# A change to a kernel

A Trainium2 kernel in raw Bass. Each change is traced through the code before it is run; then its result is given, and at the end why.

## The inputs

From the reference program:

~~~python
kernel_name = 'mk_adaln_d1_jaxref_r4_19ba95'
~~~

The reference program's inputs, by name, type and shape:

~~~text
L0_attn_u: float32 [2, 2048, 512]
L0_attn_W_in: float32 [2320, 512]
L0_attn_W_conv: float32 [1280, 1, 4]
L0_attn_b_conv: float32 [1280]
L0_attn_dt_bias: float32 [16]
L0_attn_A_log: float32 [16]
L0_attn_Dp: float32 [16]
L0_attn_norm_w: float32 [1024]
L0_attn_W_out: float32 [512, 1024]
L0_ffn_wq_gate: int32 [1408, 512]
L0_ffn_s_gate: float32 [1408]
L0_ffn_wq_up: int32 [1408, 512]
L0_ffn_s_up: float32 [1408]
L0_ffn_wq_down: int32 [512, 1408]
L0_ffn_s_down: float32 [512]
L0_c: float32 [2, 512]
L0_wmod: float32 [512, 3072]
~~~

## The kernel

This version passes the check below. Parts that the changes do not touch are left out, as marked.

~~~python
from contextlib import ExitStack
import concourse.bass as bass
from concourse import mybir
F32 = mybir.dt.float32
FR = mybir.dt.float32r
I32 = mybir.dt.int32
ALU = mybir.AluOpType
ACT = mybir.ActivationFunctionType
AX_X = mybir.AxisListType.X
P = 128
EPS = 1e-5
FLOOR = 0.25
# ... lines 13 to 16 left out
def before(n):
    return n - 1
def after(n):
    return n + 1
def wait(eng, sem, n, per, c):
    v = count(n, per, c)
    if v > 0:
        eng.wait_ge(sem, v)
# ... lines 25 to 28 left out
def column_halves(nc, out, lhsT, rhs):
    for i in (0, P // 2):
        s = slice(i, i + P // 2)
        mm = nc.tensor.matmul(out[s, :], lhsT[:, s], rhs, start=True, stop=True, tile_position=(0, i))
# ... lines 33 to 35 left out
class Setup:
    ROWS = 3
    GROUP = 32
    def __init__(self, nc, T, A, sem):
        self.nc, self.T, self.A = nc, T, A
        KD = T.D // P
        Z, X0 = T.DI - T.ZQ, T.DI + T.H
        self.c_in, self.param_in, self.row_in, self.wout_in = (
            sem(s) for s in ("c_in", "param_in", "row_in", "wout_in"))
        self.mod_in = [[sem(f"mod_in{s}_{half}") for half in range(2)] for s in range(6)]
        self.silu_c_done, self.mod_done, self.mod_read, self.cols_done, self.cols_read = (
            sem(s) for s in ("silu_c_done", "mod_done", "mod_read", "cols_done", "cols_read"))
        self.gate_step, self.spread_done, self.rows_done, self.rows_read = (
# ... lines 49 to 55 stand in the diff
        block = lambda t, k, n: t[:, 0:k * n].rearrange("p (k n) -> p k n", n=n)
        self.stage = [(block(flat(A.siluz), KD, T.ZQ + T.H), 0, KD, Z, X0),
                      (block(flat(A.raw), KD, 5 * P), 0, KD, X0, X0 + 5 * P),
                      (block(flat(A.xc[1]), KD, 5 * P), 0, KD, X0 + 5 * P, X0 + 10 * P),
                      (block(A.S[0], 2, 4 * P), 0, 2, 0, 4 * P),
# ... lines 61 to 68 left out
        self.mod_rows = [flat(A.zdt[1])[:, 0:T.D], A.XD[:, 0:T.D]]
# ... lines 70 to 77 stand in the diff
        T, A = self.T, self.A
        r = 0
        for src in (T.bconv, T.normw, T.sgate_in, T.sup_in, T.sdown):
# ... lines 81 to 88 left out
    def sync(self, sp, load_x):
        nc, T, A = self.nc, self.T, self.A
        KF = len(self.wo_stage)
# ... lines 92 to 107 left out
        for s in range(2, 6):
            if s in (2, 4):
                sp.wait_ge(self.mod_done, s - 1)
            elif s == 3:
                sp.wait_ge(self.win_low, 1)
                sp.wait_ge(self.param_turned, 1)
            else:
# ... lines 115 to 126 stand in the diff
        nc.gpsimd.memset(A.Btok[:], 0.0).then_inc(self.wide_cleared, 1)
# ... lines 128 to 147 left out
        A = self.A
# ... lines 149 to 158 left out
        nc, A = self.nc, self.A
# ... lines 160 to 169 left out
    def exp_A(self, act):
        act.wait_ge(self.row_in, 16 * self.ROWS)
        self.nc.scalar.activation(self.A.negA[:], self.A.negA[:], ACT.Exp).then_inc(self.a_done, 1)
# ... lines 173 to 191 stand in the diff
        self.nc.vector.scalar_tensor_tensor(A.Wolo[:, k, :], w, A.normw[:, k:k + 1],
                                            A.Wohi[:, k, :].bitcast(F32), ALU.mult, ALU.subtract) \
            .then_inc(self.wout_low, 1)
    def read_params(self, dve):
        nc, T, A = self.nc, self.T, self.A
# ... lines 197 to 215 left out
        nc, A = self.nc, self.A
# ... lines 217 to 241 left out
        T, A = self.T, self.A
        self.nc.vector.tensor_tensor(T.gate2c[:], T.gate2c[:], A.sdown.unsqueeze(2).broadcast_to([P, T.D // P, 2]),
                                     ALU.mult).then_inc(self.gate_step, 1)
    def tensor(self, pe, transpose_ln):
        pe.wait_ge(self.silu_c_done, 1)
        self.section(pe, 0)
        self.section(pe, 1)
        pe.wait_ge(self.const_step, 6)
        self.turn_cols(pe, 0)
        transpose_ln()
        self.turn_cols(pe, 1)
        pe.wait_ge(self.win_low, 1)
    def section(self, pe, s):
        KD = self.T.D // P
# ... lines 256 to 265 left out
        A = self.A
# ... lines 267 to 277 left out
    def turn_params(self, pe):
        T, A = self.T, self.A
# ... lines 280 to 283 left out
        for k in range(4):
            mm = self.nc.tensor.transpose(self.turned[:, r + k * m:r + (k + 1) * m], w[:, k, :], A.ident[0:m, 0:m])
        mm.then_inc(self.param_turned, 1)
    def gate_rows(self, pe):
        A = self.A
        for b in range(2):
            pe.wait_ge(self.spread_done, b + 1)
            pe.wait_ge(self.mod_read, 5 + b)
            for k in range(self.T.D // P):
                mm = self.nc.tensor.matmul(A.psum[5 + b][:, k * P:(k + 1) * P], A.gsp[b][:, k, :], A.ident[:],
                                           start=True, stop=True)
            mm.then_inc(self.rows_done, 1)
# ... lines 296 to 309 stand in the diff
    sem = lambda name: ctx.enter_context(nc.semaphore(name))
    setup = Setup(nc, T, A, sem)
    resid_in, cs_out = sem("resid_in"), sem("cs_out")
    wq_in, wq_out, widened, measured, top_step = (
        sem(s) for s in ("wq_in", "wq_out", "widened", "measured", "top_step"))
    ghi_done, glo_done = sem("ghi_done"), sem("glo_done")
    x_in, x1_out = ([sem(f"{s}{c}") for c in range(NC)] for s in ("x_in", "x1_out"))
    cs_in = [sem(f"cs_in{f}") for f in range(2)]
# ... lines 318 to 323 stand in the diff
    stats_step, normed, split, softplus_step, sums_step = (
        sem(s) for s in ("stats_step", "normed", "split", "softplus_step", "sums_step"))
    conv_even, conv_odd = sem("conv_even"), sem("conv_odd")
    tail_step, diff_done, G_masked, M_done, Xdec_done = (
        sem(s) for s in ("tail_step", "diff_done", "G_masked", "M_done", "Xdec_done"))
    yoff_read, ydiag_read, S_step = sem("yoff_read"), sem("ydiag_read"), sem("S_step")
    rstd_step, XD_done, y_summed, gate_z, gated, rs_step, out_step = (
        sem(s) for s in ("rstd_step", "XD_done", "y_summed", "gate_z", "gated", "rs_step", "out_step"))
    accs, tps = A.psum[0:2], A.psum[2:4]
    small, yoff, ydiag, state = A.psum[4:8]
    x_d, x1_d = T.x, T.x1
    hT = (A.hThi, A.hTlo)
    h32 = A.XD[:, :].rearrange("p (k t) -> p k t", k=KD)
# ... lines 337 to 375 stand in the diff
        return 4 * NC * u + k - 2 * min(u, 2) - (min(k, 2) if u < 2 else 0) - (4 if u == N - 1 else 0)
# ... lines 377 to 388 left out
    def has_own(n):
        return n != N
    NWQ = T.wq.shape[0] // P
    EXTRA = (6, 11)
    assert NWQ == 2 * N + 1
    def wq_chunk(n, s):
        return 2 * n + s + sum(n >= e for e in EXTRA)
    def wq_rows(t, q):
        return t[q * P:(q + 1) * P, :]
    def has_before(n):
        return n != 0
# ... lines 400 to 410 left out
    def _(sp):
        def rows(t, b, n, c):
# ... lines 413 to 420 stand in the diff
                sp.dma_start(A.xl[c][:], rows(x_d, b, n, c) if n != N else rows(x1_d, 0, 0, c)) \
# ... lines 422 to 424 left out
        def load_wq(n, s):
            q = wq_chunk(n, s)
            wait(sp, measured, q, 1, 0)
            wait(sp, wq_out, q, 16, 0)
            sp.dma_start(A.wst[:].bitcast(I32), wq_rows(T.wq, q)).then_inc(wq_in, 16)
        def store_wq(n, s):
            q = wq_chunk(n, s)
            wait(sp, widened, q, 1, 1)
            sp.dma_start(wq_rows(T.wf, q), A.wst[:]).then_inc(wq_out, 16)
        def load_resid(u, b, c):
            if c:
                wait(sp, x1_out[0], u, 16, 16)
# ... lines 437 to 446 stand in the diff
            if n in EXTRA:
                load_wq(n, -1)
# ... lines 449 to 454 left out
                    spread_sums(sp, u, 1, f)
# ... lines 456 to 462 stand in the diff
                sp.dma_start(T.cs_d.rearrange("c h l -> (c h) l"), A.csT[:]).then_inc(cs_out, 16)
                wait(sp, cs_out, n, 16, 16)
                if n == 0:
# ... lines 466 to 471 stand in the diff
                load_resid(u, b, 1)
            if has_own(n):
                if n != N - 1:
                    load_wq(n, 1)
                    store_wq(n, 1)
                else:
                    a_wait(sp, a_filled, n, ("z", 3), 1)
                    sp.wait_ge(wq_out, NWQ * 16)
                    ff.load_weights(sp)
# ... lines 481 to 487 stand in the diff
# ... lines 488 to 491 left out
    def _(pool):
# ... lines 493 to 501 left out
        def rstd_next(n):
            if n != N:
                rstd(after(n))
# ... lines 505 to 511 stand in the diff
            nc.gpsimd.tensor_tensor(A.XD[:].rearrange("p (h d) -> p h d", h=H),
# ... lines 513 to 532 stand in the diff
            if bef:
# ... lines 534 to 544 stand in the diff
    @block.scalar
# ... lines 546 to 552 stand in the diff
                    k = 2 * j + q
                    last = nc.scalar.activation(h32[:, k, :], ps[:, q * SC:(q + 1) * SC], ACT.Identity,
                                                bias=T.modc[:, 2 * (n == N), k, b:b + 1],
                                                scale=T.modc[:, 2 * (n == N) + 1, k, b:b + 1])
                last.then_inc(t_emptied, 1)
        def widen(n, s):
            wait(act, wq_in, wq_chunk(n, s), 16, 16)
            nc.scalar.activation(A.wst[:], A.wst[:].bitcast(I32), ACT.Copy, bias=-ZERO_POINT) \
                .then_inc(widened, 1)
        def measure(n, s):
            q = wq_chunk(n, s)
            wait(act, wq_out, q, 16, 16)
            nc.scalar.activation(A.wst[:], A.wst[:], ACT.Square, accum_out=A.wsq[:, q:q + 1]).then_inc(measured, 1)
# ... lines 566 to 568 left out
        def measure_second(n):
            if n != N - 1:
                measure(n, 1)
# ... lines 572 to 574 left out
        def widen_second(n):
            if n != N - 1:
                widen(n, 1)
# ... lines 578 to 598 left out
        def evac_zdt(n, b, c):
            ps = a_wait(act, a_filled, n, ("zdt", c), 1)
            if c == 0:
                wait(act, gated, before(n), NC, 0)
                wait(act, softplus_step, before(n), SP_STEPS, 0)
            nc.scalar.activation(A.zdt[b][:, c, :], ps[:, 0:ZQ + H], ACT.Copy).then_inc(a_emptied, 1)
        def silu_q(n, b):
            a_wait(act, a_emptied, n, ("zdt", 1), 1)
            z = A.zdt[b][:, :, 0:ZQ]
# ... lines 608 to 614 stand in the diff
                    wait_for(act, Xdec_done, Xdec_count(u, c))
# ... lines 616 to 638 stand in the diff
# ... lines 639 to 641 left out
        def exp_decay(u, c, f):
# ... lines 643 to 651 left out
            nc.scalar.activation(x, x, ACT.Exp, scale=-1.0).then_inc(decay_done, 1)
# ... lines 653 to 655 left out
        def square(u, c):
# ... lines 657 to 667 stand in the diff
# ... lines 668 to 692 left out
            silu_tile(n, b, 5)
            evac_tile(n, b, 8)
            setup.read_mod(act, 5)
# ... lines 696 to 702 stand in the diff
            measure(n, 0)
            evac_ln(after(n), 1 - b, n)
            silu_tile(n, b, 8)
            setup.read_gate_row(act, 0)
            setup.read_gate_row(act, 1)
# ... lines 708 to 714 stand in the diff
            exp_sums(n)
            measure_second(n)
        def turn(n, b):
            u = before(n)
            own, bef, nxt = has_own(n), has_before(n), has_next(n)
# ... lines 720 to 751 left out
            if own:
# ... lines 753 to 755 left out
# ... lines 756 to 767 stand in the diff
# ... lines 768 to 773 left out
            if bef:
                evac_g(n, u, 1, 0)
                evac_g(n, u, 1, 1)
# ... lines 777 to 784 stand in the diff
            if nxt:
                evac_ln(after(n), 1 - b, n)
            if own:
                silu_z(n, 3)
# ... lines 789 to 796 stand in the diff
                exp_decay(n, 0, 1)
        def drain():
# ... lines 799 to 811 left out
# ... lines 812 to 830 stand in the diff
    @block.vector
    def _(dve):
# ... lines 833 to 840 left out
        def norm(n, turn_n, c):
            wait(dve, rstd_step, n, 2 * NC, 2 * c + 2)
# ... lines 843 to 849 stand in the diff
# ... lines 850 to 934 left out
        def heads(x, f):
            return x[:, f * W:(f + 1) * W].rearrange("p (h d) -> p h d", h=HH)
# ... lines 937 to 943 stand in the diff
            o = 2 * NC * H + c * H
            nc.vector.tensor_tensor(A.X[:].rearrange("p (h d) -> p h d", h=H),
                                    A.X[:].rearrange("p (h d) -> p h d", h=H),
                                    A.e3[:, o:o + H].unsqueeze(2).broadcast_to([P, H, HD]),
# ... lines 948 to 956 stand in the diff
# ... lines 957 to 989 left out
        def read_state(u, b, c, f):
# ... lines 991 to 994 left out
            if fresh(u, c):
                nc.vector.tensor_copy(s, state[:, 0:W]).then_inc(S_step, 1)
            else:
                wait_for(dve, S_step, S_count(u, 4 * c + 2))
# ... lines 999 to 1009 stand in the diff
# ... lines 1010 to 1017 left out
        def first():
# ... lines 1019 to 1087 left out
            setup.wout_lo(dve, 3)
            setup.wout_lo(dve, 4)
# ... lines 1090 to 1095 stand in the diff
            if bef:
# ... lines 1097 to 1189 left out
                stats(after(n), 1)
# ... lines 1191 to 1196 stand in the diff
            if own:
# ... lines 1198 to 1211 left out
                split_h(after(n), n, 1)
# ... lines 1213 to 1218 stand in the diff
            mask_G(u)
# ... lines 1220 to 1248 left out
            ff.hidden(dve, 0, 6)
# ... lines 1250 to 1255 stand in the diff
            ff.norm(dve, 1, 1)
# ... lines 1257 to 1263 stand in the diff
    @block.tensor
# ... lines 1265 to 1271 stand in the diff
                    for q in range(2):
                        k = 2 * j + q
                        mm = nc.tensor.transpose(ps[:, q * SC + c * P:q * SC + (c + 1) * P],
                                                 A.xl[c][:, k * P:(k + 1) * P], A.ident[:])
                mm.then_inc(t_filled, 1)
        def product(out, pairs, parts):
            last = len(pairs) * len(parts) - 1
            i = 0
            for wp, ap in parts:
                for lhs, rhs in pairs:
                    mm = nc.tensor.matmul(out, lhs(wp, ap), rhs(wp, ap), start=(i == 0), stop=(i == last))
# ... lines 1283 to 1316 left out
        def cumulate(n):
# ... lines 1318 to 1322 left out
            mm = nc.tensor.matmul(small[0:NC * H, 2 * P:3 * P], a, A.triu[:], start=True, stop=True)
# ... lines 1324 to 1329 left out
        def transpose_x(n, u, b, c):
# ... lines 1331 to 1344 stand in the diff
                return
            s = slice(c * P, (c + 1) * P)
            wait(pe, silu_done, u, MX, MX)
# ... lines 1348 to 1350 left out
            else:
                wait_for(pe, S_step, S_count(before(u), 0))
            nc.tensor.matmul(yoff[:, 0:W], A.xc[1 - b][:, MX - 1, s], A.S[1 - b][:, f * W:(f + 1) * W],
# ... lines 1354 to 1360 stand in the diff
                pe.wait_ge(setup.rows_read, 2)
            if ps is state:
# ... lines 1363 to 1368 stand in the diff
                                   A.X[:, g * HD:(g + 1) * HD])
            mm.then_inc(ydiag_done, 1)
        def states(n, u, c, f):
# ... lines 1372 to 1378 stand in the diff
                wait(pe, ydiag_read, u, 2 * NC, 2 * c + 2)
                wait_for(pe, S_step, S_count(u, 4 * c))
            nc.tensor.matmul(state[:, 0:W], A.Btok[:], A.X[:, f * W:(f + 1) * W],
# ... lines 1382 to 1411 stand in the diff
                    for k in halves[f]:
                        nc.tensor.matmul(ps[:], A.gThi[:, k, :], Wo[w][:, k, :], start=(k == 0 and w == 0), stop=False)
# ... lines 1414 to 1424 stand in the diff
            project_zdt(n, 1)
            setup.turn_params(pe)
            pe.wait_ge(setup.win_low, 2)
# ... lines 1428 to 1522 left out
        def drain(project):
            n, u, b = N, N - 1, 0
# ... lines 1525 to 1533 stand in the diff
# ... lines 1534 to 1558 left out
# ... lines 1559 to 1565 stand in the diff
    HID_GROUPS = ((0, 1), (1, 3), (3, 7), (7, 11))
    DOWN_GROUPS = ((0, 5), (5, 11))
    def __init__(self, nc, T, B, sem):
        self.nc, self.T, self.B = nc, T, B
        self.KD, self.KH = T.D // P, T.HID // P
        self.N = len(self.TURNS)
        self.NC = [size // P for _, _, size in self.TURNS]
        self.first = [sum(self.NC[:t]) for t in range(self.N + 1)]
        self.uses = [[sum(n > c for n in self.NC[:t]) for c in range(4)] for t in range(self.N + 1)]
        self.resid_in = sem("ff_resid_in")
        self.x_in, self.out_sent = ([sem(f"{s}{c}") for c in range(4)] for s in ("ff_x_in", "ff_out_sent"))
        self.t_filled, self.t_emptied = sem("ff_t_filled"), sem("ff_t_emptied")
# ... lines 1578 to 1587 left out
        self.row_banks, self.tps, self.downs = (bank[1], bank[4]), (bank[2], bank[5]), (bank[6], bank[7])
# ... lines 1589 to 1592 left out
    def hidden_tile(self, t, part, m):
        B, KH = self.B, self.KH
# ... lines 1595 to 1598 left out
        b, start, _ = self.TURNS[t]
        return tensor[b][start + c * P:start + (c + 1) * P, :]
    def load_weights(self, sp):
        T, B = self.T, self.B
# ... lines 1603 to 1617 left out
        B, T = self.B, self.T
# ... lines 1619 to 1658 left out
    def evac_ln(self, act, t, tiles):
        T, B, KD = self.T, self.B, self.KD
        b, _, size = self.TURNS[t]
# ... lines 1662 to 1668 left out
    def scalar(self, act):
        KD = self.KD
# ... lines 1671 to 1778 left out
    def tensor(self, pe, drain, last_bank_free):
        pe.wait_ge(self.flag_step, 2)
        wide = pe.value_load(self.B.flag[0:1, 0:1], min_val=0, max_val=1)
        with pe.If(wide == 0):
            self.program(pe, FR, drain, last_bank_free)
        with pe.Else():
            self.program(pe, F32, drain, last_bank_free)
# ... lines 1786 to 1833 left out
def adaln_block(nc, T):
    T.D, T.DI, T.CD, T.H, T.HD, T.S, T.HID = 512, 1024, 1280, 16, 64, 2048, 1408
    T.NIN = T.DI + T.CD + T.H
    T.SC, T.SC2 = 256, 512
    T.ZQ = 256
    KD, KI, MX, KH = T.D // P, T.DI // P, T.CD // P, T.HID // P
    NC = T.SC // P
    T.x1 = nc.dram_tensor("x1_scratch", [2, T.S, T.D], F32, kind="Internal").ap()
    T.wf = nc.dram_tensor("widened_scratch", list(T.wq.shape), F32, kind="Internal").ap()
    T.cs_d = nc.dram_tensor("sums_scratch", [NC, T.H, P], F32, kind="Internal").ap()
    with ExitStack() as outer:
        def sb(ctx, name, shape, dt=F32):
            return ctx.enter_context(nc.sbuf_tensor(name, shape, dt))
        psum = [outer.enter_context(nc.psum_tensor(f"bank{i}", [P, 512], F32)) for i in range(8)]
        T.modc = sb(outer, "modc", [P, 4, KD, 2])
        T.neg_half = sb(outer, "neg_half", [P, 1])
        T.gate2c, T.wtop = sb(outer, "gate2_cols", [P, KD, 2]), sb(outer, "wtop", [P, 1])
        T.params = sb(outer, "params", [P, MX + KI + 2 * KH + KD])
        T.sgate, T.sup = T.params[:, MX + KI:MX + KI + KH], T.params[:, MX + KI + KH:MX + KI + 2 * KH]
# ... lines 1853 to 1856 left out
        T.gate_row = [sb(outer, f"gate_row{b}", [P, T.D]) for b in range(2)]
        with ExitStack() as ctx:
            A = Tensors()
            A.psum, A.ident = psum, ident
            A.Whi, A.Wlo = sb(ctx, "W_in_high", [P, KD, T.NIN], FR), sb(ctx, "W_in_low", [P, KD, T.NIN], FR)
            A.raw = sb(ctx, "conv_in", [P, MX, 3 + T.SC])
            xc0, S0 = sb(ctx, "xBC0", [P, MX, T.SC]), sb(ctx, "state0", [P, T.DI])
            zdt0 = sb(ctx, "z_dt0", [P, NC, T.ZQ + T.H])
# ... lines 1865 to 1873 stand in the diff
            A.gate1c = sb(ctx, "gate1_cols", [P, KD, 2])
            A.gtmp = [sb(ctx, f"gate_sign{i}", [P, KD, 2]) for i in range(2)]
# ... lines 1876 to 1882 stand in the diff
            A.tail = [sb(ctx, f"conv_tail{b}", [P, MX, 3]) for b in range(2)]
            A.xc = [xc0, sb(ctx, "xBC1", [P, MX, T.SC])]
            A.siluz = sb(ctx, "silu_z", [P, NC, T.DI - T.ZQ])
            A.zdt = [zdt0, sb(ctx, "z_dt1", [P, NC, T.ZQ + T.H])]
# ... lines 1887 to 1893 left out
# ... lines 1894 to 1901 stand in the diff
# ... lines 1902 to 1935 left out
    T = Tensors()
    T.x = put("x", inputs["L0_attn_u"])
# ... lines 1938 to 1940 left out
    T.winT = put("W_inT", np.concatenate([w_in[:, :di], w_in[:, -h:], w_in[:, di:-h]], axis=1))
    T.woutT = put("W_outT", np.asarray(inputs["L0_attn_W_out"]).T)
    T.wconv = put("W_conv", inputs["L0_attn_W_conv"])
    T.bconv = put("b_conv", inputs["L0_attn_b_conv"])
    T.dtb = put("dt_bias_in", inputs["L0_attn_dt_bias"])
    T.alog = put("A_log", inputs["L0_attn_A_log"])
    T.Dp = put("Dp", inputs["L0_attn_Dp"])
    T.normw = put("norm_w", inputs["L0_attn_norm_w"])
    wq = [np.ascontiguousarray(np.asarray(inputs[f"L0_ffn_wq_{w}"]).T).reshape(-1, 512) for w in ("gate", "up", "down")]
    T.wq = put("wqT", np.concatenate(wq, axis=0))
    T.sgate_in = put("s_gate", inputs["L0_ffn_s_gate"])
    T.sup_in = put("s_up", inputs["L0_ffn_s_up"])
    T.sdown = put("s_down", inputs["L0_ffn_s_down"])
    T.cT = put("cT_in", np.asarray(inputs["L0_c"]).T)
    T.wmod = put("w_mod", inputs["L0_wmod"])
    T.out = nc.dram_tensor("out", inputs["L0_attn_u"].shape, F32, kind="ExternalOutput").ap()
# ... lines 1957 to 1959 left out
~~~

## The check

Each version is built for the chip and then run in the instruction-level simulator with its race detector on. The run must end, and the outputs must be finite and agree with the reference within bounds. A version can fail by a data race, a semaphore race, a deadlock, NaN or inf, wrong values, a read of memory that it has not written, or a refusal by the build. The simulator fills memory that was never written with NaN and refuses most reads of bytes that still belong to an earlier tile.

## Change 1, to the kernel above

~~~diff
--- before.py
+++ after.py
@@ -49,7 +49,7 @@
             sem(s) for s in ("gate_step", "spread_done", "rows_done", "rows_read"))
         self.param_turned, self.param_read = sem("param_turned"), sem("param_read")
         self.win_high, self.win_low, self.const_step = sem("win_high"), sem("win_low"), sem("const_step")
-        self.a_done, self.a_ready, self.wout_scaled = sem("a_done"), sem("a_ready"), sem("wout_scaled")
+        self.a_done, self.a_ready = sem("a_done"), sem("a_ready")
         self.wout_high, self.wout_low = sem("wout_high"), sem("wout_low")
         self.wide_cleared, self.pick_done = sem("wide_cleared"), sem("pick_done")
         flat = lambda t: t[:, :, :].rearrange("p a b -> p (a b)")
@@ -70,8 +70,7 @@
         self.wide_c = A.Btok[:].rearrange("p (k j) -> p k j", k=KD)
         self.cols = [A.psum[7][:, 2 * KD * s:2 * KD * (s + 1)].rearrange("p (k b) -> p k b", b=2) for s in range(6)]
         self.gates = {2: A.gate1c, 5: T.gate2c}
-        self.wo_stage = [A.ob[:], A.xr[:], A.S[0][:, 0:T.D], A.S[1][:, 0:T.D], A.S[1][:, T.D:2 * T.D],
-                         A.yt[:, 0:T.D], A.yt[:, T.D:2 * T.D]]
+        self.wo_stage = [A.wst[:], A.xr[:]] + [t[:, h * T.D:(h + 1) * T.D] for t in (A.S[0], A.S[1], A.yt) for h in range(2)]
         self.prow, self.wrow = flat(A.Gm)[:, 0:P], A.X[:, 0:4 * P]
         self.turned = A.psum[4]
     def load_params(self, act):
@@ -115,12 +114,9 @@
                 sp.wait_ge(self.win_low, 3)
             section(s)
         for k in range(KF):
-            if k in (2, 3):
-                sp.wait_ge(self.win_low, k + 2)
-            elif k == 5:
-                sp.wait_ge(self.win_low, len(self.stage))
+            if k in (2, 4, 6):
+                sp.wait_ge(self.win_low, k // 2 + 3)
             sp.dma_start(self.wo_stage[k], T.woutT[k * P:(k + 1) * P, :]).then_inc(self.wout_in, 16)
-        sp.dma_start(A.Wo[:], T.woutT[KF * P:, :].rearrange("(k p) n -> p k n", p=P)).then_inc(self.wout_in, 16)
     def gpsimd(self, pool, rstd):
         nc, T, A = self.nc, self.T, self.A
         step = self.const_step
@@ -173,19 +169,12 @@
     def read_gate_row(self, act, b):
         act.wait_ge(self.rows_done, b + 1)
         self.nc.scalar.activation(self.T.gate_row[b][:], self.A.psum[5 + b][:], ACT.Copy).then_inc(self.rows_read, 1)
-    def wout_hi(self, act):
-        A = self.A
-        act.wait_ge(self.wout_in, 16 * (len(self.wo_stage) + 1))
-        for k, w in enumerate(self.wo_stage):
-            self.nc.scalar.activation(A.Wohi[:, k, :], w, ACT.Identity, scale=A.normw[:, k:k + 1]) \
-                .then_inc(self.wout_high, 1)
-    def wout_scale(self, act):
-        A, KF = self.A, len(self.wo_stage)
-        act.wait_ge(self.wout_in, 16 * (KF + 1))
-        for k in range(self.T.DI // P - KF):
-            w = A.Wo[:, k, :]
-            self.nc.scalar.activation(w, w, ACT.Identity, scale=A.normw[:, KF + k:KF + k + 1]) \
-                .then_inc(self.wout_scaled, 1)
+    def wout_hi(self, act, k):
+        A, w = self.A, self.wo_stage[k]
+        if k == 0:
+            act.wait_ge(self.wout_in, 16 * len(self.wo_stage))
+        self.nc.scalar.activation(A.Wohi[:, k, :], w, ACT.Identity, scale=A.normw[:, k:k + 1]) \
+            .then_inc(self.wout_high, 1)
     def wout_lo(self, dve, k):
         A, w = self.A, self.wo_stage[k]
         dve.wait_ge(self.wout_high, k + 1)
@@ -296,14 +285,13 @@
 def mixer_stage(nc, T, A, ff, ctx):
     D, DI, H, HD = T.D, T.DI, T.H, T.HD
     KD, KI = D // P, DI // P
-    KF = KI - 1
     MX = T.CD // P
     SC, NC = T.SC, T.SC // P
     N = 2 * T.S // SC
     HH = H // 2
     W = HH * HD
     SP_STEPS = 17
-    T_USES, A_USES = 12, 18
+    T_USES, E_USES, A_USES = 12, 8, 16
     X0 = DI + H
     ZQ = T.ZQ
     Z = DI - ZQ
@@ -318,6 +306,7 @@
     cs_done, G_done = sem("cs_done"), sem("G_done")
     a_filled, a_emptied = sem("a_filled"), sem("a_emptied")
     t_filled, t_emptied = sem("t_filled"), sem("t_emptied")
+    out_filled, out_scaled = sem("out_filled"), sem("out_scaled")
     yoff_done, ydiag_done, state_done = sem("yoff_done"), sem("ydiag_done"), sem("state_done")
     silu_done, siluq_done, e3_done, edt_done, decay_done, sq_done = (
         sem(s) for s in ("silu_done", "siluq_done", "e3_done", "edt_done", "decay_done", "sq_done"))
@@ -337,39 +326,53 @@
     Win = (A.Whi, A.Wlo)
     Wo = (A.Wohi, A.Wolo)
     PARTS = ((0, 0), (0, 1), (1, 0))
-    A_ORDER = [("zdt", 0), ("zdt", 1)] + [("m", m) for m in range(9)] + [("out", 0)] + \
-              [("m", m) for m in range(9, MX)] + [("z", j) for j in range(4)] + [("out", 1)]
+    A_ORDER = [("zdt", 0), ("zdt", 1)] + [("m", m) for m in range(MX)] + [("z", j) for j in range(4)]
     T_ORDER = [("x", 0, 0), ("x", 0, 1), ("x", 0, 2), ("x", 1, 0), ("x", 1, 1), ("x", 1, 2),
                ("g", 0, 0), ("g", 0, 1), ("g", 1, 0), ("g", 1, 1), ("ln", 0), ("ln", 1)]
-    def a_slot(n, key):
-        if n == 0:
-            return [k for k in A_ORDER if k[0] != "out"].index(key), 0
-        order = A_ORDER if n != N else [k for k in A_ORDER if k[0] == "out"]
-        return order.index(key), -2
     def a_wait(eng, sem_, n, key, back):
-        r, off = a_slot(n, key)
-        wait(eng, sem_, n, A_USES, off + r + back)
-        return accs[r % 2] if n != N else state
-    def t_slot(n, key):
-        if n == -1:
-            return key[1], 0, 0
-        if n == 0:
-            return key[1], 2, 0
-        order = T_ORDER if n != N else [k for k in T_ORDER if k[0] != "ln" and k != ("x", 1, 2)]
-        return order.index(key), -8, n
-    def t_wait(eng, sem_, n, key, back):
-        r, off, m = t_slot(n, key)
-        wait(eng, sem_, m, T_USES, off + r + back)
-        return tps[(r + off) % 2 if n != N else 0]
+        r = A_ORDER.index(key)
+        wait(eng, sem_, n, A_USES, r + back)
+        return accs[r % 2]
+    def out_bank(n):
+        return ydiag if n != N else state
+    def wait_for(eng, sem_, v):
+        if v > 0:
+            eng.wait_ge(sem_, v)
+    def t_order(n):
+        return T_ORDER if n != N else [k for k in T_ORDER if k[0] != "ln" and k != ("x", 1, 2)]
+    def t_bank(n, key):
+        return tps[0] if n == N else tps[key[1] if n < 1 else T_ORDER.index(key) % 2]
+    def t_full(eng, n, key):
+        if n < 1:
+            eng.wait_ge(t_filled, 2 * (n + 1) + key[1] + 1)
+        else:
+            eng.wait_ge(t_filled, T_USES * n - 8 + t_order(n).index(key) + 1)
+        return t_bank(n, key)
+    def t_read(eng, n, key):
+        if n < 1:
+            eng.wait_ge(t_emptied, 2 * (n + 1) + key[1] + 1)
+        else:
+            eng.wait_ge(t_emptied, E_USES * n - 4 + [k for k in t_order(n) if k[0] != "g"].index(key) + 1)
+    def t_free(eng, n, key):
+        if n < 1:
+            wait_for(eng, t_emptied, 2 * n + key[1] + 1)
+            return t_bank(n, key)
+        order = t_order(n)
+        r = order.index(key) - (2 if n != N else 1)
+        if r < 0:
+            eng.wait_ge(t_emptied, E_USES * n - 4 + r + 1)
+        elif order[r][0] == "g":
+            _, c, f = order[r]
+            wait(eng, glo_done, before(n), 2 * NC, 2 * c + f + 1)
+        else:
+            t_read(eng, n, order[r])
+        return t_bank(n, key)
     def ydiag_bank(n, f):
         return state if f and n != N else ydiag
     def fresh(u, c):
         return u < 2 and c == 0
     def final(u, c):
         return u >= N - 2 and c == NC - 1
-    def wait_for(eng, sem_, v):
-        if v > 0:
-            eng.wait_ge(sem_, v)
     def yoff_count(u, k):
         return 2 * NC * u + k - 2 * min(u, 2) - (min(k, 2) if u < 2 else 0)
     def S_count(u, k):
@@ -413,8 +416,7 @@
             return t[b][bass.ds(start_token(n, SC) + c * P, P), :]
         def load_x(n, b):
             if n != 0:
-                r, off, m = t_slot(-1 if n == 1 else before(before(n)), ("ln", 1))
-                wait(sp, t_filled, m, T_USES, off + r + 1)
+                t_full(sp, -1 if n == 1 else before(before(n)), ("ln", 1))
             for c in range(NC):
                 if n == N:
                     sp.wait_ge(x1_out[c], 16)
@@ -437,10 +439,10 @@
             else:
                 wait(sp, x1_out[NC - 1], u, 16, 0)
             if u == 0 and c == 0:
-                sp.wait_ge(setup.wout_low, KF)
+                sp.wait_ge(setup.wout_low, KI)
             sp.dma_start(A.xr[:], rows(x_d, 1 - b, u, c)).then_inc(resid_in, 16)
         def store_x1(u, b, c):
-            wait(sp, out_step, u, 2 * NC, 2 * (c + 1))
+            wait(sp, out_step, u, NC, c + 1)
             sp.dma_start(rows(x1_d, 1 - b, u, c), A.xr[:]).then_inc(x1_out[c], 16)
         def turn(n, b):
             u = before(n)
@@ -456,7 +458,8 @@
             if n in EXTRA:
                 store_wq(n, -1)
             if has_own(n):
-                load_wq(n, 0)
+                if n != 0:
+                    load_wq(n, 0)
                 wait(sp, sums_step, n, 3, 3)
                 for f in range(2):
                     wait(sp, cs_in[f], n, 16 * NC, 0)
@@ -466,6 +469,9 @@
                     sp.wait_ge(setup.mod_done, 5)
                 for f in range(2):
                     spread_sums(sp, n, 0, f)
+                if n == 0:
+                    sp.wait_ge(setup.wout_low, 1)
+                    load_wq(n, 0)
                 store_wq(n, 0)
             if has_before(n):
                 store_x1(u, b, 0)
@@ -481,7 +487,7 @@
             if has_before(n):
                 store_x1(u, b, 1)
             if n == N - 1:
-                t_wait(sp, t_filled, n, ("ln", 1), 1)
+                t_full(sp, n, ("ln", 1))
                 ff.load_x(sp, 1)
         turns(prologue, lambda: turn(0, 0), turn)
         turn(N, 0)
@@ -505,7 +511,7 @@
             else:
                 ff.rstd(pool, 1)
         def times_D(n, u, c):
-            t_wait(pool, t_emptied, n, ("x", c, 1), 1)
+            t_read(pool, n, ("x", c, 1))
             wait(pool, sq_done, u, NC, c)
             if c == 0:
                 wait(pool, split, n, 2 * NC, 2 * NC)
@@ -513,20 +519,12 @@
                                     A.X[:].rearrange("p (h d) -> p h d", h=H),
                                     A.Drow[:].unsqueeze(2).broadcast_to([P, H, HD]), ALU.mult).then_inc(XD_done, 1)
         def inv_rms(n, u, c):
-            if u != 0:
-                r, off = a_slot(u, ("out", c))
-                wait(pool, a_emptied, u, A_USES, off + r + 1)
+            wait(pool, out_scaled, u, NC, c + 1 - NC)
             wait(pool, sq_done, u, NC, c + 1)
             nc.gpsimd.tensor_scalar(A.rs[:, c:c + 1], A.ssq[:, c:c + 1], 1.0 / DI, EPS, ALU.mult, ALU.add) \
                 .then_inc(rs_step, 1)
             wait(pool, rs_step, u, 2 * NC, 2 * c + 1)
             nc.gpsimd.tensor_tensor(A.rs[:, c:c + 1], A.rs[:, c:c + 1], T.neg_half[:], ALU.pow).then_inc(rs_step, 1)
-        def residual(n, u, b, c):
-            a_wait(pool, a_emptied, n, ("out", c), 1)
-            nc.gpsimd.tensor_tensor(A.ob[:], A.ob[:], T.gate_row[1 - b][:], ALU.mult).then_inc(out_step, 1)
-            wait(pool, out_step, u, 2 * NC, 2 * c + 1)
-            wait(pool, resid_in, u, NC * 16, (c + 1) * 16)
-            nc.gpsimd.tensor_tensor(A.xr[:], A.ob[:], A.xr[:], ALU.add).then_inc(out_step, 1)
         def turn(n, b):
             u = before(n)
             own, bef, nxt = has_own(n), has_before(n), has_next(n)
@@ -534,11 +532,9 @@
                 times_D(n, u, 0)
                 times_D(n, u, 1)
                 inv_rms(n, u, 0)
-                residual(n, u, b, 0)
             rstd_next(n)
             if bef:
                 inv_rms(n, u, 1)
-                residual(n, u, b, 1)
         turns(lambda: setup.gpsimd(pool, lambda: rstd(0)), lambda: turn(0, 0), turn)
         turn(N, 0)
         ff.gpsimd(pool)
@@ -546,7 +542,7 @@
     def _(act):
         def evac_ln(n, b, turn_n):
             for j in range(2):
-                ps = t_wait(act, t_filled, turn_n, ("ln", j), 1)
+                ps = t_full(act, turn_n, ("ln", j))
                 if j == 0 and turn_n != -1:
                     wait(act, sq_done, before(turn_n), NC, NC)
                 for q in range(2):
@@ -608,7 +604,7 @@
             nc.scalar.activation(z, z, ACT.Silu).then_inc(siluq_done, 1)
         def evac_x(n, u, c):
             for f in range(2):
-                ps = t_wait(act, t_filled, n, ("x", c, f), 1)
+                ps = t_full(act, n, ("x", c, f))
                 if f == 0:
                     wait(act, ydiag_done, u, 2 * NC, 2 * c)
                     wait_for(act, state_done, state_count(u, 2 * c))
@@ -616,23 +612,17 @@
                     wait(act, XD_done, u, NC, c)
                 nc.scalar.activation(A.X[:, f * W:(f + 1) * W], ps[:, 0:W], ACT.Copy).then_inc(t_emptied, 1)
         def evac_B(n, u, c):
-            ps = t_wait(act, t_filled, n, ("x", c, 2), 1)
+            ps = t_full(act, n, ("x", c, 2))
             wait_for(act, state_done, state_count(u, 2 * c))
             nc.scalar.activation(A.Btok[:], ps[:, 0:P], ACT.Copy).then_inc(t_emptied, 1)
         def evac_g(n, u, c, f):
-            ps = t_wait(act, t_filled, n, ("g", c, f), 1)
+            ps = t_full(act, n, ("g", c, f))
             if f == 0 and c:
-                a_wait(act, a_filled, n, ("out", 0), 1)
-            elif f == 0 and u != 0:
-                a_wait(act, a_filled, u, ("out", 1), 1)
-            k = min(4 * f + 4, KF)
-            nc.scalar.activation(A.gThi[:, 4 * f:k, :].rearrange("p k t -> p (k t)"), ps[:, 0:(k - 4 * f) * P],
-                                 ACT.Copy).then_inc(ghi_done, 1)
-        def evac_g_last(n, u, c):
-            ps = t_wait(act, t_filled, n, ("g", c, 1), 1)
-            wait(act, glo_done, u, 2 * NC, 2 * c + 2)
-            nc.scalar.activation(A.gT[:, :, :].rearrange("p k t -> p (k t)"), ps[:, (KF - 4) * P:W], ACT.Copy) \
-                .then_inc(t_emptied, 2)
+                wait(act, out_filled, u, NC, 1)
+            elif f == 0:
+                wait(act, out_filled, u, NC, 0)
+            nc.scalar.activation(A.gThi[:, 4 * f:4 * f + 4, :].rearrange("p k t -> p (k t)"), ps[:, 0:W], ACT.Copy) \
+                .then_inc(ghi_done, 1)
         def exp_sums(u):
             wait(act, sums_step, u, 3, 3)
             wait_for(act, S_step, S_count(u, 0))
@@ -657,11 +647,6 @@
             wait(act, gated, u, NC, c + 1)
             wait(act, rs_step, u, 2 * NC, 2 * c + 2 - 2 * NC)
             nc.scalar.activation(A.XD[:], A.yt[:], ACT.Square, accum_out=A.ssq[:, c:c + 1]).then_inc(sq_done, 1)
-        def scale_out(n, u, c):
-            ps = a_wait(act, a_filled, n, ("out", c), 1)
-            wait(act, rs_step, u, 2 * NC, 2 * c + 2)
-            wait(act, out_step, u, 2 * NC, 2 * c)
-            nc.scalar.activation(A.ob[:], ps[:], ACT.Identity, scale=A.rs[:, c:c + 1]).then_inc(a_emptied, 1)
         def first():
             n, b = 0, 0
             setup.exp_A(act)
@@ -696,7 +681,14 @@
             widen(n, 0)
             evac_tile(n, b, 9)
             silu_tile(n, b, 6)
-            setup.wout_hi(act)
+            setup.wout_hi(act, 0)
+            setup.wout_hi(act, 1)
+            setup.wout_hi(act, 2)
+            setup.wout_hi(act, 3)
+            setup.wout_hi(act, 4)
+            setup.wout_hi(act, 5)
+            setup.wout_hi(act, 6)
+            setup.wout_hi(act, 7)
             silu_tile(n, b, 7)
             silu_z(n, 0)
             silu_z(n, 1)
@@ -708,7 +700,6 @@
             widen_second(n)
             silu_tile(n, b, 9)
             silu_z(n, 2)
-            setup.wout_scale(act)
             silu_z(n, 3)
             exp_decay(n, 0, 0)
             exp_decay(n, 0, 1)
@@ -756,12 +747,8 @@
                 measure_extra(n)
                 silu_q(n, b)
                 evac_tile(n, b, 8)
-            if bef:
-                evac_g_last(n, u, 0)
             if own:
                 widen(n, 0)
-            if bef:
-                scale_out(n, u, 0)
             if own:
                 evac_tile(n, b, 9)
                 measure(n, 0)
@@ -777,8 +764,6 @@
                 square(u, 1)
             if own:
                 silu_tile(n, b, 7)
-            if bef:
-                evac_g_last(n, u, 1)
             if own:
                 widen_second(n)
                 silu_z(n, 2)
@@ -789,8 +774,6 @@
                 silu_tile(n, b, 8)
                 silu_tile(n, b, 9)
                 exp_decay(n, 0, 0)
-            if bef:
-                scale_out(n, u, 1)
             if own:
                 measure_second(n)
                 exp_sums(n)
@@ -812,19 +795,15 @@
             exp_decay(u, 1, 1)
             evac_g(n, u, 0, 1)
             ff.silu_gate(act, 0, 4)
-            evac_g_last(n, u, 0)
             ff.silu_gate(act, 0, 5)
             ff.silu_gate(act, 0, 6)
             ff.silu_gate(act, 0, 7)
             ff.silu_gate(act, 0, 8)
             evac_g(n, u, 1, 0)
-            scale_out(n, u, 0)
             evac_g(n, u, 1, 1)
             ff.silu_gate(act, 0, 9)
-            evac_g_last(n, u, 1)
             square(u, 1)
             ff.silu_gate(act, 0, 10)
-            scale_out(n, u, 1)
         turns(lambda: setup.scalar(act, lambda: evac_ln(0, 0, -1)), first, turn)
         drain()
         ff.scalar(act)
@@ -843,7 +822,7 @@
             nc.vector.tensor_scalar(A.xl[c][:], A.xl[c][:], A.mv[c][:, 0:1], A.rstd[:, c:c + 1],
                                     ALU.subtract, ALU.mult).then_inc(normed, 1)
         def split_h(n, turn_n, c):
-            t_wait(dve, t_emptied, turn_n, ("ln", 1), 1)
+            t_read(dve, turn_n, ("ln", 1))
             if turn_n != -1:
                 a_wait(dve, a_filled, turn_n, ("z", 3), 1)
             wait(dve, split, n, 2 * NC, 2 * c)
@@ -937,7 +916,7 @@
         def decay_X(n, u, c):
             if final(u, c):
                 return
-            t_wait(dve, t_emptied, n, ("x", c, 1), 1)
+            t_read(dve, n, ("x", c, 1))
             wait(dve, e3_done, u, 1, 1)
             wait(dve, ydiag_done, u, 2 * NC, 2 * c + 2)
             wait(dve, XD_done, u, NC, c + 1)
@@ -948,9 +927,9 @@
                                     ALU.mult).then_inc(Xdec_done, 1)
         def free_y(n, u, c):
             if c:
-                t_wait(dve, t_filled, n, ("g", 0, 1), 1)
+                t_full(dve, n, ("g", 0, 1))
             elif u != 0:
-                t_wait(dve, t_filled, u, ("g", 1, 1), 1)
+                t_full(dve, u, ("g", 1, 1))
             wait(dve, sq_done, u, NC, c)
         def read_yoff(n, u, b, c, f):
             if fresh(u, c):
@@ -999,11 +978,19 @@
                 nc.vector.tensor_tensor(s, state[:, 0:W], s, ALU.add).then_inc(S_step, 1)
         def low_g(n, u, c, f):
             wait(dve, ghi_done, u, 2 * NC, 2 * c + f + 1)
-            ps = t_wait(dve, t_filled, n, ("g", c, f), 1)
-            k = min(4 * f + 4, KF)
-            nc.vector.tensor_tensor(A.gTlo[:, 4 * f:k, :].rearrange("p k t -> p (k t)"), ps[:, 0:(k - 4 * f) * P],
-                                    A.gThi[:, 4 * f:k, :].rearrange("p k t -> p (k t)").bitcast(F32),
+            ps = t_full(dve, n, ("g", c, f))
+            nc.vector.tensor_tensor(A.gTlo[:, 4 * f:4 * f + 4, :].rearrange("p k t -> p (k t)"), ps[:, 0:W],
+                                    A.gThi[:, 4 * f:4 * f + 4, :].rearrange("p k t -> p (k t)").bitcast(F32),
                                     ALU.subtract).then_inc(glo_done, 1)
+        def residual(n, u, b, c):
+            ps = out_bank(n)
+            wait(dve, out_filled, u, NC, c + 1)
+            wait(dve, rs_step, u, 2 * NC, 2 * c + 2)
+            nc.vector.scalar_tensor_tensor(ps[:], ps[:], A.rs[:, c:c + 1], T.gate_row[1 - b][:], ALU.mult, ALU.mult) \
+                .then_inc(out_scaled, 1)
+            wait(dve, out_scaled, u, NC, c + 1)
+            wait(dve, resid_in, u, NC * 16, (c + 1) * 16)
+            nc.vector.tensor_tensor(A.xr[:], ps[:], A.xr[:], ALU.add).then_inc(out_step, 1)
         def top_square(n):
             if n == N - 1:
                 wait(dve, measured, NWQ, 1, 0)
@@ -1090,6 +1077,7 @@
             setup.wout_lo(dve, 5)
             split_h(after(n), n, 1)
             setup.wout_lo(dve, 6)
+            setup.wout_lo(dve, 7)
         def turn(n, b):
             u = before(n)
             own, bef, nxt = has_own(n), has_before(n), has_next(n)
@@ -1191,6 +1179,8 @@
             if bef:
                 low_g(n, u, 1, 0)
                 low_g(n, u, 1, 1)
+            if bef:
+                residual(n, u, b, 0)
             if nxt:
                 norm(after(n), n, 0)
                 norm(after(n), n, 1)
@@ -1213,6 +1203,8 @@
             if bef:
                 read_state(u, b, 1, 0)
                 read_state(u, b, 1, 1)
+            if bef:
+                residual(n, u, b, 1)
         def drain():
             n, u, b = N, N - 1, 0
             decay_S(u, b, 0, 0)
@@ -1250,6 +1242,7 @@
             ff.hidden(dve, 0, 7)
             low_g(n, u, 1, 0)
             low_g(n, u, 1, 1)
+            residual(n, u, b, 0)
             ff.hidden(dve, 0, 8)
             ff.norm(dve, 1, 0)
             ff.stats(dve, 1, 1)
@@ -1257,7 +1250,7 @@
             ff.hidden(dve, 0, 9)
             ff.hidden(dve, 0, 10)
             decay_S(u, b, 1, 1)
-            wait(dve, out_step, N, 2 * NC, 0)
+            residual(n, u, b, 1)
         turns(prologue, first, turn)
         drain()
         ff.vector(dve)
@@ -1265,7 +1258,7 @@
     def _(pe):
         def transpose_ln(n, turn_n):
             for j in range(2):
-                ps = t_wait(pe, t_emptied, turn_n, ("ln", j), -1)
+                ps = t_free(pe, turn_n, ("ln", j))
                 for c in range(NC):
                     if j == 0:
                         wait(pe, normed, n, NC, c + 1)
@@ -1331,14 +1324,14 @@
             s = slice(c * P, (c + 1) * P)
             for f in range(2):
                 wait(pe, silu_done, u, MX, 4 * f + 4)
-                ps = t_wait(pe, t_emptied, n, ("x", c, f), -(n != N))
+                ps = t_free(pe, n, ("x", c, f))
                 for q in range(4):
                     mm = nc.tensor.transpose(ps[:, q * P:(q + 1) * P], A.xc[1 - b][:, 4 * f + q, s], A.ident[:])
                 mm.then_inc(t_filled, 1)
         def transpose_B(n, u, b, c):
             s = slice(c * P, (c + 1) * P)
             wait(pe, silu_done, u, MX, MX - 1)
-            ps = t_wait(pe, t_emptied, n, ("x", c, 2), -(n != N))
+            ps = t_free(pe, n, ("x", c, 2))
             nc.tensor.transpose(ps[:, 0:P], A.xc[1 - b][:, MX - 2, s], A.ident[:]).then_inc(t_filled, 1)
         def y_off(u, b, c, f):
             if fresh(u, c):
@@ -1354,7 +1347,7 @@
                              start=True, stop=True).then_inc(yoff_done, 1)
         def y_diag(n, u, c, f):
             wait(pe, M_done, u, 2 * NC, 2 * c + f + 1)
-            t_wait(pe, t_emptied, n, ("x", c, f), 1)
+            t_read(pe, n, ("x", c, f))
             ps = ydiag_bank(n, f)
             if u == 0 and c == 0 and f == 0:
                 pe.wait_ge(setup.gate_step, 8)
@@ -1363,6 +1356,8 @@
                 wait_for(pe, S_step, S_count(u, 4 * c))
             else:
                 wait(pe, ydiag_read, u, 2 * NC, 2 * c + f)
+                if c == 0:
+                    wait(pe, out_step, u, NC, 0)
             for h in range(HH):
                 g = f * HH + h
                 mm = column_halves(nc, ps[:, h * HD:(h + 1) * HD], A.L[f][:, h, :],
@@ -1372,7 +1367,7 @@
             if final(u, c):
                 return
             wait_for(pe, Xdec_done, Xdec_count(u, c + 1))
-            t_wait(pe, t_emptied, n, ("x", c, 2), 1)
+            t_read(pe, n, ("x", c, 2))
             if f:
                 wait_for(pe, S_step, S_count(u, 4 * c + 3))
             else:
@@ -1382,30 +1377,24 @@
                              start=True, stop=True).then_inc(state_done, 1)
         def transpose_g(n, u, c, f):
             wait(pe, gated, u, NC, c + 1)
-            if n != N:
-                ps = t_wait(pe, t_emptied, n, ("g", c, f), -1)
-            elif f == 0:
-                ps = t_wait(pe, t_emptied, n, ("g", c, 0), 0)
-            else:
-                ps = tps[0]
-                wait(pe, glo_done, u, 2 * NC, 2 * c + 1)
+            ps = t_free(pe, n, ("g", c, f))
             for q in range(4):
                 k = 4 * f + q
                 mm = nc.tensor.transpose(ps[:, q * P:(q + 1) * P], A.yt[:, k * P:(k + 1) * P], A.ident[:])
             mm.then_inc(t_filled, 1)
         def project_out(n, u, c):
+            ps = out_bank(n)
             wait(pe, ghi_done, u, 2 * NC, 2 * c + 1)
             if n == 1:
-                pe.wait_ge(setup.wout_scaled, KI - KF)
-                pe.wait_ge(setup.wout_low, KF)
-            if n != N:
-                ps = a_wait(pe, a_emptied, n, ("out", c), -1)
-            elif c == 0:
+                pe.wait_ge(setup.wout_low, KI)
+            if c:
+                wait(pe, out_step, u, NC, 1)
+            elif n != N:
+                wait(pe, ydiag_read, u, 2 * NC, 2 * NC)
+            else:
                 wait_for(pe, S_step, S_count(u, 4))
-                ps = state
-            else:
-                ps = a_wait(pe, a_emptied, n, ("out", c), 0)
-            halves = (range(0, 4), range(4, KF))
+                wait(pe, ydiag_read, u, 2 * NC, 2)
+            halves = (range(0, 4), range(4, KI))
             for f in range(2):
                 wait(pe, ghi_done, u, 2 * NC, 2 * c + f + 1)
                 for w in range(2):
@@ -1414,11 +1403,8 @@
             for f in range(2):
                 wait(pe, glo_done, u, 2 * NC, 2 * c + f + 1)
                 for k in halves[f]:
-                    nc.tensor.matmul(ps[:], A.gTlo[:, k, :], A.Wohi[:, k, :], start=False, stop=False)
-            t_wait(pe, t_emptied, n, ("g", c, 1), 1)
-            for k in range(KI - KF):
-                mm = nc.tensor.matmul(ps[:], A.gT[:, k, :], A.Wo[:, k, :], start=False, stop=(k == KI - KF - 1))
-            mm.then_inc(a_filled, 1)
+                    mm = nc.tensor.matmul(ps[:], A.gTlo[:, k, :], A.Wohi[:, k, :], start=False, stop=(k == KI - 1))
+            mm.then_inc(out_filled, 1)
         def first():
             n, b = 0, 0
             project_zdt(n, 0)
@@ -1525,9 +1511,9 @@
             scores_G(n, u, b)
             y_off(u, b, 0, 0)
             wait(pe, split, N, 2 * NC, 2 * NC)
-            wait(pe, a_emptied, N, A_USES, -3)
+            wait(pe, a_emptied, N, A_USES, -1)
             project(0, 0)
-            wait(pe, a_emptied, N, A_USES, -2)
+            wait(pe, a_emptied, N, A_USES, 0)
             wait(pe, G_masked, u, 1, 1)
             ff.rows(pe)
             transpose_x(n, u, b, 0)
@@ -1559,7 +1545,7 @@
             project_out(n, u, 1)
             project(0, 10)
         turns(lambda: setup.tensor(pe, lambda: transpose_ln(0, -1)), first, turn)
-        ff.tensor(pe, drain, lambda: wait(pe, a_emptied, N, A_USES, 0))
+        ff.tensor(pe, drain, lambda: wait(pe, out_step, N, NC, 0))
 class FeedForward:
     TURNS = [(0, 0, 256), (0, 256, 256)] + \
             [(b, t, 512) for t in range(0, 2048, 512) for b in (1, 0) if (b, t) != (0, 0)]
@@ -1865,9 +1851,7 @@
             A.xl = [sb(ctx, f"x_tile{c}", [P, T.D]) for c in range(NC)]
             A.wst = sb(ctx, "wq_rows", [P, 512])
             A.triu, A.ones = sb(ctx, "triu", [P, P]), sb(ctx, "ones", [P, P])
-            KF = KI - 1
-            A.Wohi, A.Wolo = (sb(ctx, s, [P, KF, T.D], FR) for s in ("W_out_high", "W_out_low"))
-            A.Wo = sb(ctx, "W_out", [P, KI - KF, T.D])
+            A.Wohi, A.Wolo = (sb(ctx, s, [P, KI, T.D], FR) for s in ("W_out_high", "W_out_low"))
             A.cT, A.pick = sb(ctx, "cT", [P, KD, 2]), sb(ctx, "pick", [P, 2])
             A.wconv, A.bconv = sb(ctx, "wconv", [P, MX, 4]), T.params[:, 0:MX]
             A.normw, A.sdown = T.params[:, MX:MX + KI], T.params[:, MX + KI + 2 * KH:MX + KI + 2 * KH + KD]
@@ -1876,7 +1860,6 @@
             A.wsq = sb(ctx, "wq_squares", [P, T.wq.shape[0] // P])
             A.dtb, A.negA, A.Drow = sb(ctx, "dt_bias", [P, T.H]), sb(ctx, "negA", [P, T.H]), sb(ctx, "Drow", [P, T.H])
             A.xr = sb(ctx, "x_resid", [P, T.D])
-            A.ob = sb(ctx, "branch", [P, T.D])
             A.bst = [sb(ctx, f"bn_stats{c}", [P, 6]) for c in range(NC)]
             A.mv = [sb(ctx, f"mean_var{c}", [P, 2]) for c in range(NC)]
             A.rstd, A.rs, A.ssq = (sb(ctx, s, [P, NC]) for s in ("rstd", "inv_rms", "square_sum"))
@@ -1894,8 +1877,7 @@
             A.X, A.XD = sb(ctx, "X", [P, T.DI]), sb(ctx, "X_D", [P, T.DI])
             A.Btok = sb(ctx, "B_rows", [P, P])
             A.yt = sb(ctx, "y", [P, T.DI])
-            A.gThi, A.gTlo = (sb(ctx, s, [P, KF, P], FR) for s in ("gT_high", "gT_low"))
-            A.gT = sb(ctx, "gT", [P, KI - KF, P])
+            A.gThi, A.gTlo = (sb(ctx, s, [P, KI, P], FR) for s in ("gT_high", "gT_low"))
             A.S = [S0, sb(ctx, "state1", [P, T.DI])]
             A.gsp = [A.X[:, b * T.D:(b + 1) * T.D].rearrange("p (k j) -> p k j", k=KD) for b in range(2)]
             A.hThi, A.hTlo = sb(ctx, "h_high", [P, KD, T.SC], FR), sb(ctx, "h_low", [P, KD, T.SC], FR)
~~~

### Trace

1. Hunks, in order.
- Setup: `wout_scaled` dropped; `wo_stage` becomes 8 entries: `A.wst`, `A.xr`, halves of `S[0]`, `S[1]`, `yt`.
- Setup.sync: waits `win_low` 4, 5, 6 at k = 2, 4, 6; the `A.Wo` DMA goes.
- `wout_hi(act, k)` per k; `wout_scale` removed.
- `E_USES = 8`, `A_USES = 16`; new `out_filled`, `out_scaled`; "out" leaves `A_ORDER`.
- `t_full`, `t_read`, `t_free`, `t_bank` replace `t_wait`; `out_bank` is new.
- SP: `out_step` per turn is NC; `load_wq(0, 0)` moves behind `wout_low` 1.
- Pool: `residual` removed; `inv_rms` waits `out_scaled`.
- ACT: `evac_g` covers 4 blocks; `evac_g_last`, `scale_out` removed.
- DVE: `low_g` full width; new `residual` in place in PSUM; `wout_lo(7)`.
- PE: `t_free`; `y_diag` waits `out_step`; `project_out` writes `ydiag` (`state` at n = N).
- Allocation: `Wohi`, `Wolo`, `gThi`, `gTlo` grow to KI; `Wo`, `ob`, `gT` go.

2. Space, per partition. `Wohi` and `Wolo` gain 2048 bytes each, `Wo` and `ob` free 2048 each. `gThi` and `gTlo` gain 512 each, `gT` frees 512. Net growth is 512 bytes; the total cannot be formed.

3. Staging waits. Old: `S[0]` low half at `win_low` 4, `S[1]` at 5, `yt` at `len(self.stage)`. New: both halves of `S[0]` at 4, `S[1]` at 5, `yt` at 6. `block(A.S[0], 2, 4 * P)` spans all 1024 columns of `S[0]` and is stage entry 3, so 4 frees both halves. The remaining stage entries are left out, so 6 against `len(self.stage)` cannot be counted. `wout_in` total is 8 × 16, matching `16 * len(self.wo_stage)`.

4. `A.wst` as staging. Does the quantised load overwrite it early? `load_wq(0, 0)` follows `sp.wait_ge(setup.wout_low, 1)`; `wout_lo(0)` waits `wout_high` 1, so both readers have finished. EXTRA is (6, 11), so no other load precedes.

5. ACT order in `first()`. The printed context reads `widen(n, 0)`, `evac_tile(n, b, 9)`, `silu_tile(n, b, 6)`, then `setup.wout_hi(act, 0)`. Does `widen(0, 0)` depend on something later in the same stream?
- `widen` begins `wait(act, wq_in, wq_chunk(0, 0), 16, 16)`. `wq_chunk(0, 0)` = 0, so ACT blocks until `wq_in` ≥ 16.
- `wq_in` is incremented only by `load_wq`. At n = 0 the first one now stands behind `sp.wait_ge(setup.wout_low, 1)`.
- `wout_low` is incremented only by `wout_lo`, which begins `dve.wait_ge(self.wout_high, k + 1)`.
- `wout_high` is incremented only by `wout_hi` on ACT, whose first call comes three calls after `widen(n, 0)`.
The Trainium skill, "PSUM — Partial Sum Buffer", states that the ScalarE queue is strict FIFO, so `wout_hi(0)` cannot pass the blocked wait. Is the hunk inside `first()`? It lies at lines 696 to 702, between `setup.read_mod(act, 5)` and `measure(n, 0)`, with n = 0. In the old code `load_wq(0, 0)` had no such wait and `wo_stage[0]` was `A.ob`. The cycle ACT → SP → DVE → ACT closes on every schedule: `wq_in`, `wout_low` and `wout_high` all stay 0.

6. Anything earlier than the hang? New accesses before it are the eight staging DMAs. `A.wst` has no earlier user in the printed lines. The `yt` wait depends on the left-out stage list; with two 512-column halves over KD = 4 rows, `S[0]`, `S[1]` and `yt` following as entries 3, 4, 5 fit 4, 5, 6, though the order is unseen. All of `S[0]` is released by step 3.

7. Build legality. `scalar_tensor_tensor(ps, ps, A.rs[:, c:c+1], T.gate_row, ...)` on DVE has one PSUM tensor input, an SBUF pointer scalar and an fp32 PSUM output. `tensor_tensor(A.xr, ps, A.xr)` has one PSUM input. `A.gThi[:, 4f:4f+4, :]` is 512 columns against `ps[:, 0:W]`, W = 512. `wait_for` is moved, still defined. No printed line still names `A.Wo`, `A.ob`, `A.gT`, `KF` in the mixer or `t_wait`. The operands are within the rules.

8. Transpose counts. `t_filled`: turns −1 and 0 give 4; turn 1 index 0 waits 12 − 8 + 1 = 5, correct. `t_emptied`: 4 after turn 0, then 8 per turn (6 x, 2 ln); `t_read(1, x00)` = 8 − 4 + 1 = 5. `t_free` at n = −1: −1 and 0, no wait; n = 0: 1 and 2. At n = 1, x00: r = −2, wait 3 (ln0 of turn 0, bank 0); x01 waits 4. g10 (index 8) waits `glo_done` for g00; ln0 waits g10. At n = 16, x00: r = −1, wait 124, all of turn 15. `low_g` waits `ghi_done`, so `glo_done` covers both readers of the bank. These counts agree.

9. Output bank. For n != N, `project_out(c=0)` waits `ydiag_read` 4u + 4, so both chunks have left `ydiag`; c = 1 waits `out_step` 2u + 1; the next `y_diag(c=0, f=0)` waits `out_step` 2u + 2. DVE `residual` waits `out_filled`, `rs_step`, then its own `out_scaled` before the add. `resid_in` follows the previous `x1_out`. `states` writes `state`, not `ydiag`. The first matmul carries `start=(k == 0 and w == 0)`. The ordering of DVE `residual(0)` against PE's stream is in left-out lines.

10. Removed waits. `scale_out` carried `rs_step` and `out_step`: the first moves into `residual`, the second guarded `ob`, now gone. `inv_rms` waits `out_scaled` 2u + c − 1, the previous read of `rs[:, c]`: at u = 1, c = 0 that is 1. Drain: `a_emptied` 16 × 16 − 1 and 16 × 16 match the old 18 × 16 − 3 and − 2 in meaning, up to which slot was last. `last_bank_free` waits `out_step` 32, the final residual.

11. Weighing. The build should accept the operands, and the 512-byte growth is an unquantified small risk. The counts of steps 8 to 10 hold but are never reached. The cycle of step 5 is certain on every schedule and lies in turn 0, ahead of every new steady-state access. The forecast is a hang: ACT at `wq_in`, SP at `wout_low`.

Verdict before the run: it deadlocks (chance of passing: 3 in 100).

### Result

The version deadlocked.

~~~text
DeadlockException: Deadlock detected!
simulate(): machine quiescent with 41 timeline(s) still parked — deadlock:
  core 0 I-10680: parked on SemWait { wait: SyncWait { sync_type: semaphore, id: 193, ant_name: Some("a_emptied"), wait_mode: sem_ge_imm, wait_value: Some(12), wait_reg: None }, receive_overhead_ns: 29 }
  core 0 I-1632: parked on SemWait { wait: SyncWait { sync_type: semaphore, id: 177, ant_name: Some("wq_in"), wait_mode: sem_ge_imm, wait_value: Some(16), wait_reg: None }, receive_overhead_ns: 8 }
~~~

## Trying a fix

Step 5 found this fault: the parked wait for `wq_in` at 16 is `widen(0, 0)`. The other line, `a_emptied` at 12, needs `evac_tile(n, b, 9)`, which stands behind that widening. The repair puts widening and its measure behind `wout_hi`, `evac_tile`, `evac_ln` and the gate rows.

~~~diff
--- before.py
+++ after.py
@@ -679,5 +679,4 @@
             evac_tile(n, b, 8)
             setup.read_mod(act, 5)
-            widen(n, 0)
             evac_tile(n, b, 9)
             silu_tile(n, b, 6)
@@ -693,9 +692,10 @@
             silu_z(n, 0)
             silu_z(n, 1)
-            measure(n, 0)
             evac_ln(after(n), 1 - b, n)
             silu_tile(n, b, 8)
             setup.read_gate_row(act, 0)
             setup.read_gate_row(act, 1)
+            widen(n, 0)
+            measure(n, 0)
             widen_second(n)
             silu_tile(n, b, 9)
~~~

ACT now supplies `wout_high`, tile 9 and the `evac_ln` that `split_h` needs before it waits for `wq_in`, so SP can load, store and go on to `load_wq(0, 1)`. The order of widen, measure and `widen_second` stays. The remaining risk is the unseen order of PE and DVE in later turns, where `project_out` waits for `ydiag_read` and `residual` for `out_filled`; the first hang could have hidden a cycle there. Chance of passing: 77 in 100.

The patched version passed the check.

The pass confirms that the patch cures the fault in the simulator; no chip ran it. The part of the move that also puts `evac_ln` and the gate rows first adds order that no run showed to be needed; its use rests on where left-out DVE lines call `wout_lo(0)`. The ScalarE work that stood between `widen(n, 0)` and `measure(n, 0)` now comes before both. The cycle feared in later turns did not appear.

## Why change 1 failed

A wait is safe only if the increment that it counts can be reached without passing that wait. The rule follows from the code and from the strict order of the ScalarE queue. Before the change the same ScalarE order was safe, because turn 0's load did not wait for `wout_low`. A chip would hang too (not run): the Trainium skill, "Debugging Trainium Hangs", names unsatisfiable semaphore waits as a cause.

The trace in hindsight. The forecast was right, and step 5 decided it. One clause of step 11 is false: not all counts of steps 8 to 10 go unreached, since the turn −1 waits of step 8 run in the prologue's `transpose_ln(0, -1)` and `evac_ln(0, 0, -1)`, ahead of `first()`. The printed message does not show where SP and DVE parked.

Steps 3 and 6 rested on the left-out stage list, and step 6's order of `S[1]` and `yt` was a guess. Step 2 could not form a total, step 9 left the DVE ordering to unseen lines, and step 10 hedged on the last slot.

The deadlock came in simulation, so space and operand legality passed the build. The patched version leaves the staging waits of step 3 and the counts of steps 8 to 10 untouched, and its pass settles them for the simulator only. The trace named no second fault, and none showed.

To carry over. When a reused buffer puts a new wait in front of a DMA, follow that semaphore back through every engine to its first increment, and check that the increment is not queued behind an instruction that waits for the same DMA.
